# A change to a kernel

A Trainium2 kernel in raw Bass. Each change is traced through the code before it is run; then its result is given, and at the end why.

## The inputs

From the reference program:

~~~python
kernel_name = 'mk_cond_resid_d4_seqx_r4_20ee24'
~~~

The reference program's inputs, by name, type and shape:

~~~text
x: float32 [4, 512, 512]
cond_2048: float32 [4, 512]
L0_cond_W_emb: float32 [512, 1024]
L0_cond_b_emb: float32 [1024]
L0_cond_g_norm: float32 [512]
L0_cond_W_qkv: float32 [512, 1536]
L0_cond_g_q: float32 [32]
L0_cond_g_k: float32 [32]
L0_cond_W_out: float32 [512, 512]
L1_cond_W_ih: float32 [512, 1536]
L1_cond_W_hh: float32 [512, 1536]
L1_cond_b_ih: float32 [1536]
L1_cond_b_hh: float32 [1536]
L3_cond_b: float32 [512]
~~~

## The kernel

This version passes the check below. Parts that the changes do not touch are left out, as marked.

~~~python
import math
import concourse.bass as bass
from concourse import mybir
from contextlib import ExitStack
F32 = mybir.dt.float32
BF16 = mybir.dt.bfloat16
ALU = mybir.AluOpType
ACT = mybir.ActivationFunctionType
AX = mybir.AxisListType
B, T, D, HEADS = 4, 512, 512, 16
P = 128
C = D // P
NG = 4
DH = D // HEADS
TAPS = B
PAD = TAPS - 1
TP = T + PAD
TB = T // P
NI = C * B
EPS = 1e-6
NS = C * B
R_COND, R_GN, R_B3, R_BES, R_BEH, R_BN, R_GQ, R_GK, NR = 0, 4, 5, 6, 7, 8, 9, 10, 11
def build(nc, x, vec, w_emb, w_qk, w_v, w_out, w_rz, w_n, w_hh, b_rz, out):
    with ExitStack() as ctx:
        def sb(name, shape, dt=F32):
            return ctx.enter_context(nc.sbuf_tensor(name, shape, dt))
        def sem(name):
            return ctx.enter_context(nc.semaphore(name))
        ps = ctx.enter_context(nc.psum_tensor("ps", [P, 8 * 512], F32))
        bank = [ps[:, 512 * i:512 * i + 512] for i in range(8)]
        whh = sb("whh", [P, C, 3 * D])
# ... lines 32 to 34 left out
        arena = sb("arena", [P, 36608])
        def at(first, n):
            return arena[:, first:first + n]
        used = [0]
        def take(n):
            used[0] += n
            return at(used[0] - n, n)
        w_all = take(C * 3 * D)
        wqk = w_all[:, 0:8 * D].rearrange("p (c s k n) -> p c s k n", c=C, s=2, k=C)
        wv = w_all[:, 8 * D:12 * D].rearrange("p (k n) -> p k n", k=C)
# ... lines 45 to 55 left out
        NPT = 3
# ... lines 57 to 78 left out
        PQ, PK, SS, OB = 4, 5, 6, 7
# ... lines 80 to 101 left out
        SLOT, RING, HALF = 384, 16, 8
        ring = at(19456, RING * SLOT).rearrange("p (s n) -> p s n", s=RING)
        gi_d = nc.dram_tensor("gi_d", (T // 32, B, 32, 2 * NG, P), F32).ap()
# ... lines 105 to 109 left out
        UNIT = (("n", 0), ("n", 1), (0, 0), (0, 1), ("n", 2), (1, 0), (1, 1), ("n", 3), (2, 0), (2, 1))
        FINAL, LAST_N = (PQ, PK, 0, 1), (SS, OB, PQ, PK)
        def broadcast(v):
            return v.rearrange("(a n) -> a n", a=1).broadcast_to([P, v.shape[0]])
        def gate_of(c):
            return gi_n.rearrange("p (h b c) t -> p h c b t", h=2, c=2)[:, c // 2, c % 2]
        def load_ring(e, half, first, batches=B):
            slots = slice(HALF * half, HALF * half + HALF)
            for g in range(NG):
                e.dma_start(ring[32 * g:32 * g + batches, slots, 0:2 * P],
                            gi_d[first // 32, 0:batches, first % 32:first % 32 + HALF, 2 * g:2 * g + 2, :].rearrange("b t q n -> b t (q n)")
                            ).then_inc(s_ring[half], 16)
        seq2 = at(25600, NI * TP).rearrange("p (i t) -> p i t", i=NI)
        used[0] = 33840
        def tile(shape):
            v = take(math.prod(shape[1:]))
            if len(shape) == 2:
                return v
            if len(shape) == 3:
                return v.rearrange("p (a b) -> p a b", a=shape[1])
            return v.rearrange("p (a b c) -> p a b c", a=shape[1], b=shape[2])
        NH = NI // 2
        HS = 3 * NH
        hb = tile([P, 2, 2, HS + 1])
        trn = tile([P, 2, 2, P])
        trz = tile([P, 2, 64])
        r_d0 = tile([P, 2, 2 * NH])
        pre = tile([P, 2, 2 * NH])
        z_d0 = tile([P, 2, HS])
        prd = tile([P, 8 * NI * 2 * TAPS])
        st = {n: sem(n) for n in ("s_clear", "s_open", "s_h", "s_rn", "s_z", "s_tr", "s_sig", "s_pre",
                                  "s_tanh", "s_seed_rn", "s_seed_z", "s_x3", "s_pool", "s_rzpart", "s_ataken", "s_npart", "s_nfree",
                                  "s_nseed", "s_npair")}
        s_kept = [sem("s_kept0"), sem("s_kept1")]
        s_apair = [sem("s_apair0"), sem("s_apair1")]
        RN, RZ, FA, FN = (0, 1), (2, 3), 4, 5
        N_CLEAR = 8
        def h_of(u, h):
            return hb[:, u, h, 0:HS].rearrange("p (i s) -> p i s", s=3)[:, :, 2]
        def first_rows(e, groups):
            e.wait_ge(g_take, len(UNIT) + 2)
            for g in groups:
                e.dma_start(ring[32 * g + B - 1:32 * g + B, :, 0:2 * P],
                            stg[B - 1][0:RING, 2 * P * g:2 * P * g + 2 * P]).then_inc(s_first, 16)
        def has_v(n):
            return n < 0 or (n % 4 >= 2 and n // 4 + 1 < B)
        def has_out(n):
            return n >= 4 and n % 4 < 2
        def v_of(n, i):
            return n // 4 + 1, 2 * (n % 2) + i
        def out_of(n, i):
            return n // 4 - 1, 2 * (n % 2) + i
        def has_x(n):
            return n in (1, 5, 9)
        def x_products(b):
            return C * min(b + 1, 2) + max(b - 1, 0)
        with nc.Block() as block:
            @block.sync
            def _(e):
                for c in range(0, 2):
                    e.dma_start(seq_cb[:, c, 0, PAD:TP], x[:, c, 0, :]).then_inc(l_x0[c], 16)
                e.dma_start(vecT[:].rearrange("p c r -> p (c r)"), vec).then_inc(l_vec, 16)
                e.wait_ge(l_emb[1], 16)
                for c in range(2):
                    e.dma_start(wqk[:, c].rearrange("p s k n -> p (s k n)"), w_qk[:, c, :]).then_inc(l_qk[c], 16)
                e.dma_start(wv.rearrange("p k n -> p (k n)"), w_v).then_inc(l_v, 16)
                for c in range(2, C):
                    e.dma_start(wqk[:, c].rearrange("p s k n -> p (s k n)"), w_qk[:, c, :]).then_inc(l_qk[c], 16)
                e.dma_start(seq_cb[:, :, 1, PAD:TP], x[:, :, 1, :]).then_inc(l_x[0], 16)
                e.dma_start(wout.rearrange("p k n -> p (k n)"), w_out).then_inc(l_out, 16)
                for b in range(2, B):
                    e.dma_start(seq_cb[:, :, b, PAD:TP], x[:, :, b, :]).then_inc(l_x[b - 1], 16)
                e.dma_start(whh[:].rearrange("p k n -> p (k n)"), w_hh).then_inc(s_whh, 16)
                e.wait_ge(p_v, TB * B)
                e.dma_start(w_all[:, 8 * D:12 * D], w_n).then_inc(s_wn, 16)
                for s in range(2):
                    e.wait_ge(p_proj[s], NS)
                e.dma_start(w_all[:, 0:8 * D], w_rz).then_inc(s_wih, 16)
                for s in range(2):
                    e.wait_ge(d_n[s], NS)
                e.dma_start(bias_rz, broadcast(b_rz[0:2 * D])).then_inc(g_bias, 16)
                e.dma_start(bias_hh, broadcast(b_rz[2 * D:4 * D])).then_inc(g_bias, 16)
                for b in range(B - 1):
                    e.wait_ge(g_take, UNIT.index((b, 1)) + 1)
                    for q in range(P // 32):
                        e.dma_start(gi_d[q, b].rearrange("t j n -> t (j n)"), stg[b][32 * q:32 * q + 32]).then_inc(g_store[b], 16)
                e.wait_ge(g_clear, 1)
                for g in range(NG):
                    v = b_rz[4 * D + P * g:4 * D + P * g + P]
                    e.dma_start(ring[32 * g:32 * g + B, :, 2 * P:SLOT],
                                v.rearrange("(a s n) -> a s n", a=1, s=1).broadcast_to([B, RING, P])).then_inc(s_bhn, 16)
                for b in range(B - 1):
                    e.wait_ge(g_store[b], P // 32 * 16)
                for half in range(2):
                    load_ring(e, half, HALF * half, B - 1)
                e.wait_ge(s_bhn, NG * 16)
                e.wait_ge(s_whh, 16)
                first_rows(e, (0, 1))
            @block.gpsimd
            def _(e):
                def wait(sem_, n):
                    e.wait_ge(sem_, n)
                    e.sem_inc(s_apart, 1)
                def add_shift(b):
                    for c in range(C):
                        wait(d_xn, C * b + c + 1)
                        e.tensor_scalar(xnT[:, c], xnT[:, c], modT[:, 1, c, b:b + 1], 0.0, ALU.add, ALU.add
                                        ).then_inc(g_xn, 1)
                def add_first(n):
                    wait(a_exp, 8 * n + 4)
                    if n:
                        wait(p_sum, n)
                    e.tensor_tensor(acc, pT[:, (4 * n) % NPT], pT[:, (4 * n + 1) % NPT], ALU.add).then_inc(g_acc, 1)
                def add_third(n):
                    wait(g_acc, 3 * n + 1)
                    wait(a_exp, 8 * n + 6)
                    e.tensor_tensor(acc, acc, pT[:, (4 * n + 2) % NPT], ALU.add).then_inc(g_acc, 1)
                def add_last(n):
                    wait(g_acc, 3 * n + 2)
                    wait(a_exp, 8 * n + 8)
                    e.tensor_tensor(acc, acc, pT[:, (4 * n + 3) % NPT], ALU.add).then_inc(g_acc, 1)
                def add_squares(b):
                    wait(a_xsq, C * b + C)
                    e.tensor_tensor(xsq[:, 0:2], xsq[:, 0:2], xsq[:, 2:4], ALU.add).then_inc(g_xsq, 1)
                    wait(g_xsq, 2 * b - 3)
                    e.tensor_tensor(xsq[:, 0], xsq[:, 0], xsq[:, 1], ALU.add).then_inc(g_xsq, 1)
                e.memset(ident[:], 0.0).then_inc(g_const, 1)
                wait(g_const, 1)
                e.affine_select(out=ident[:], in_=ident[:], compare_op=ALU.not_equal, fill=1.0, base=0,
                                pattern=[[-1, P]], channel_multiplier=1).then_inc(g_const, 1)
                e.memset(seq[:, :, 0:PAD], 0.0).then_inc(g_const, 1)
                for n in range(NS):
                    add_first(n)
                    if has_x(n):
                        add_shift(n // 4 + 1)
                    add_third(n)
                    if n and has_x(n + 1):
                        add_squares((n + 1) // 4 + 1)
                    if n + 1 < NS:
                        add_last(n)
            @block.scalar
            def _(e):
                def squares_x(b):
                    if b:
                        e.wait_ge(l_x[b - 1], 16)
                        e.wait_ge(p_xs, x_products(b - 1))
                    for c in range(C):
                        if b == 0:
                            e.wait_ge(l_x0[c], 16)
                        e.activation(xsq[:, c], seq_cb[:, c, b, PAD:TP], ACT.Square).then_inc(a_xsq, 1)
                def rms_x(b):
                    e.wait_ge(p_xs, x_products(b))
                    if b:
                        e.wait_ge(d_xn, C * b)
                    e.activation(rxb, bank[SS], ACT.Ln, bias=eps[:], scale=1.0 / D).then_inc(a_rx, 1)
                    e.wait_ge(a_rx, 2 * b + 1)
                    e.activation(rxb, rxb, ACT.Exp, scale=-0.5).then_inc(a_rx, 1)
                def keep(s, n):
                    e.wait_ge(p_proj[s], n + 1)
                    if n:
                        e.wait_ge(d_n[s], n)
                    e.activation(raw[:, s], bank[PQ + s], ACT.Copy).then_inc(a_raw[s], 1)
                    if n:
                        e.wait_ge(p_norm[s], n)
                    e.activation(sqb[:, s], bank[PQ + s], ACT.Square).then_inc(a_sq[s], 1)
                def rms(s, n):
                    e.wait_ge(p_norm[s], n + 1)
                    e.activation(rnb[:, s], bank[SS], ACT.Ln, bias=eps[:], scale=1.0 / DH).then_inc(a_ln[s], 1)
                    e.wait_ge(a_ln[s], n + 1)
                    e.activation(rnb[:, s], rnb[:, s], ACT.Exp, scale=-0.5).then_inc(a_rn[s], 1)
                def values(n, i):
                    b, t = v_of(n, i)
                    e.wait_ge(p_v, TB * b + t + 1)
                    if b >= 2:
                        e.wait_ge(p_pv, 4 * C * (b - 1))
                    e.activation(v_nat[:, b % 2, t], bank[PQ + i], ACT.Copy).then_inc(a_v, 1)
                def tops(n):
                    e.wait_ge(p_top, n + 1)
                    e.activation(mT[:], bank[SS], ACT.Copy).then_inc(a_top, 1)
                def exponentials(n, j):
                    i = 4 * n + j
                    if i >= NPT:
                        e.wait_ge(p_pv, i - NPT + 1)
                        m, k = divmod(i - NPT, 4)
                        e.wait_ge(g_acc, 3 * m + max(k, 1))
                    for h in range(2):
                        e.wait_ge(p_st, 2 * i + h + 1)
                        e.activation(pT[:, i % NPT, 2 * h:2 * h + 2].rearrange("p g t -> p (g t)"),
                                     ps[:, 1024 * h:1024 * h + 1024], ACT.Exp).then_inc(a_exp, 1)
                def invert(n):
                    e.wait_ge(p_sum, n + 1)
                    if n:
                        e.wait_ge(d_o, n)
                    e.activation(rsum, bank[SS], ACT.Ln).then_inc(a_lsum, 1)
                    e.wait_ge(a_lsum, n + 1)
                    e.activation(rsum, rsum, ACT.Exp, scale=-1.0).then_inc(a_rsum, 1)
# ... lines 306 to 366 left out
                def scale_x(b):
                    e.wait_ge(a_rx, 2 * b + 2)
                    if b:
                        for s in range(2):
                            e.wait_ge(p_proj[s], C * b)
                        e.wait_ge(p_v, TB * b)
                    for c in range(C):
                        e.scalar_tensor_tensor(xnT[:, c], seq_cb[:, c, b, PAD:TP], modT[:, 0, c, b:b + 1], rxb,
                                               ALU.mult, ALU.mult).then_inc(d_xn, 1)
                def norm(s, n):
                    g = (gqs[:], vecT[:, 0, R_GK:R_GK + 1])[s]
                    e.wait_ge(a_rn[s], n + 1)
                    if n >= 3:
                        e.wait_ge(p_st, 8 * (n - 3) + 8)
                    e.scalar_tensor_tensor((qT, kT)[s][:, n % 3], raw[:, s], g, rnb[:, s], ALU.mult, ALU.mult
                                           ).then_inc(d_n[s], 1)
                def maxima(n, j):
                    e.wait_ge(p_s, 4 * n + j + 1)
                    for h in range(2):
                        e.tensor_reduce(top[:, n % 2, NG * j + 2 * h:NG * j + 2 * h + 2],
                                        ps[:, 1024 * h:1024 * h + 1024].rearrange("p (g n) -> p g n", g=2),
                                        AX.X, ALU.max).then_inc(d_max, 1)
                def split(n):
                    m = top[:, n % 2].rearrange("p (t g) -> p t g", t=TB)
                    th = top_h[:].rearrange("p t (g i) -> p t g i", g=NG)
                    e.wait_ge(d_max, 8 * n + 8)
                    if n:
                        e.wait_ge(p_top, n)
                    e.tensor_scalar(th[:, :, :, 0], m, -1.0, None, ALU.mult).then_inc(d_hi, 1)
                    e.wait_ge(d_hi, n + 1)
                    e.scalar_tensor_tensor(th[:, :, :, 1], m, -1.0, th[:, :, :, 0], ALU.mult, ALU.subtract
                                           ).then_inc(d_top, 1)
                def heads_out(n):
                    b, c = divmod(n, C)
                    e.wait_ge(a_rsum, n + 1)
                    if b >= 2:
                        e.wait_ge(p_out, C * (b - 1))
                    e.tensor_tensor(oT[:, b % 2, c], bank[OB], rsum, ALU.mult).then_inc(d_o, 1)
                def add_out(n, i):
                    b, c = out_of(n, i)
                    e.wait_ge(p_out, C * b + c + 1)
                    e.tensor_tensor(seq_cb[:, c, b, PAD:TP], seq_cb[:, c, b, PAD:TP], bank[PQ + i], ALU.add
                                    ).then_inc(d_out, 1)
                def take(u):
                    e.wait_ge(g_unit, u + 1)
                    b, q = UNIT[u]
                    if b == "n":
                        e.tensor_copy(n_early[:, q].rearrange("p b t -> p (b t)"), bank[PQ + u % 2][:, 0:3 * P]
                                      ).then_inc(g_take, 1)
                    else:
                        if b == 2 and q == 0:
                            e.wait_ge(g_store[0], P // 32 * 16)
                        part = slice(D * q, D * q + D)
                        e.tensor_tensor(stg[b][:, part], bank[PQ + u % 2], bias_rz[:, part], ALU.add).then_inc(g_take, 1)
                def sum_biases():
                    e.wait_ge(g_bias, 32)
                    e.tensor_tensor(bias_rz, bias_rz, bias_hh, ALU.add).then_inc(g_sum, 1)
                    e.wait_ge(g_sum, 1)
# ... lines 425 to 525 left out
            def _(e):
                def product(dst, w, v, start, stop):
                    for g in range(NG):
                        rows = slice(32 * g, 32 * g + 32)
                        last = e.matmul(dst[rows], w[:, rows], v, start=start, stop=stop)
                    return last
                def sums_x(b):
                    if b == 0:
                        e.wait_ge(d_const, 4)
                    else:
                        e.wait_ge(a_top, 4 * (b - 1) + 2)
                    if b < 2:
                        for k in range(C):
                            e.wait_ge(a_xsq, C * b + k + 1)
                            product(bank[SS], ones[:], xsq[:, k], k == 0, k == C - 1).then_inc(p_xs, 1)
                    else:
                        e.wait_ge(g_xsq, 2 * b - 2)
                        product(bank[SS], ones[:], xsq[:, 0], True, True).then_inc(p_xs, 1)
# ... lines 544 to 560 left out
                def free(e, m, i, n):
                    if i == 1 and m in (-1, 0):
                        e.wait_ge(a_v, 2 if m else TB)
                    elif m >= -2 and has_v(m):
                        b, t = v_of(m, i)
                        e.wait_ge(a_v, TB * b + t + 1)
                    elif has_out(m):
                        b, c = out_of(m, i)
                        e.wait_ge(d_out, C * b + c + 1)
                    elif n >= 1:
                        e.wait_ge(a_sq[i], n)
# ... lines 572 to 614 left out
                def tile_x(n, i, chunks):
                    if has_v(n):
                        value_tile(n, i, chunks)
                    elif has_out(n):
                        out_tile(n, i, chunks)
# ... lines 620 to 651 left out
                def out_last(c, chunks):
                    for k in chunks:
                        if k == 0 and c < 2:
                            e.wait_ge(g_take, len(UNIT) - 1 + c)
                        if k == 0 and c >= 2:
                            e.wait_ge(a_exp, 8 * NS)
                        if k == C - 1:
                            e.wait_ge(d_o, NS)
                        done = product(bank[FINAL[c]], wout[:, k, P * c:P * c + P], oT[:, (B - 1) % 2, k], k == 0, k == C - 1)
                    if C - 1 in chunks:
                        done.then_inc(p_out, 1)
# ... lines 663 to 675 left out
                def turn_tops(n):
                    if n + 1 < NS:
                        e.wait_ge(a_ln[1], n + 2)
                    else:
                        e.wait_ge(a_lsum, n - 1)
                    e.wait_ge(d_top, n + 1)
                    for t in range(TB):
                        last = product(bank[SS][:, P * t:P * t + P], top_h[:, t], ident_h[:], True, True)
                    last.then_inc(p_top, 1)
# ... lines 685 to 713 left out
                def sums(n):
                    e.wait_ge(a_top, min(n + 2, NS))
                    if has_x(n + 1):
                        e.wait_ge(a_rx, 2 * ((n + 1) // 4 + 1) + 1)
                    e.wait_ge(g_acc, 3 * n + (3 if n + 1 < NS else 2))
                    terms = [acc] if n + 1 < NS else [acc, pT[:, (4 * n + 3) % NPT]]
                    for i, src in enumerate(terms):
                        for g in range(NG):
                            last = e.matmul(bank[SS][32 * g:32 * g + 32], ones[:, 0:32], src[:, g], start=i == 0,
                                            stop=i + 1 == len(terms))
                    last.then_inc(p_sum, 1)
                def weigh_late(n, j):
                    if j >= 2:
                        weigh(n, j - 2)
                    elif n:
                        weigh(n - 1, j + 2)
                        if j:
                            sums(n - 1)
# ... lines 732 to 734 left out
                for k in range(C):
                    e.wait_ge(l_emb[k], 16)
                    for G in range(NG):
                        last = e.matmul(bank[PQ][32 * G:32 * G + B, 0:256], vecT[:, k, 0:B], wemb[:, k, :, G, :],
                                        start=k == 0, stop=k == C - 1)
                last.then_inc(p_emb, 1)
                e.wait_ge(d_turn, 1)
                project(0, 0, range(C))
# ... lines 743 to 816 left out
        AW, NW = 114, 55
        CW = 2 * NW
        RZ_AT = [min(AW * j, 2 * D - AW) for j in range(-(-2 * D // AW))]
        N_AT = [min(a, T - NW) for a in range(P, T, NW)]
        RZ_BLOCKS = [(g, first) for g in range(P // 32, T // 32) for first in RZ_AT]
        N_BLOCKS = [(first, c, b) for first in N_AT for c in range(C) for b in (0, 2)]
        BODIES = 2 * len(N_BLOCKS)
        NRZ = len(RZ_BLOCKS)
# ... lines 825 to 831 left out
        NB, POOL_OPS, END_OPS = 8, 8, 15
# ... lines 833 to 835 left out
        def conv_part(i, held=prd):
            return held[:, wide * i:wide * i + wide].rearrange("p (i s) -> p i s", s=NB)
        def along(v):
            return v.rearrange("p (i s) -> p i s", s=1).broadcast_to([P, NI, NB])
        def conv_product(e, src, k, t, held=prd):
            return e.tensor_tensor(conv_part(k, held), along(tap[:, k]), src[:, :, bass.ds(t + k, NB)], ALU.mult)
        def conv_add(e, dst, a, b, held=prd):
            return e.tensor_tensor(conv_part(dst, held), conv_part(a, held), conv_part(b, held), ALU.add)
        stores = [(P * i, P, 4 * j, 4) for i in range(TB - 1) for j in range(4)]
        stores += [(T - P, 64, 0, NI), (T - 64, 32, 0, NI), (T - 32, 32, 0, NI)]
        def store(e, first, n, item, items):
            if first + n < T:
                e.wait_ge(st["s_pool"], POOL_OPS * ((first + n) // NB) + 2)
            else:
                e.wait_ge(s_end, END_OPS)
                e.wait_ge(st["s_pool"], POOL_OPS * (T // NB - 1) + 2)
            e.dma_start(out[:, item:item + items, first:first + n], seq[:, item:item + items, first:first + n]).then_inc(s_store, 16)
        with nc.Block() as block:
            @block.sync
            def _(e):
# ... lines 856 to 867 left out
                def bring_n(r):
                    first, c, b = N_BLOCKS[r // 2]
                    e.dma_start(n_fixed, wn[:, 2 * (r % 2):2 * (r % 2) + 2, P * c:P * c + P]).then_inc(st["s_npair"], 16)
                    for i in range(2):
                        e.dma_start(n_moving[:, i].rearrange("p (b t) -> p b t", b=2),
                                    seq_cb[:, 2 * (r % 2) + i, b:b + 2, PAD + first:PAD + first + NW]).then_inc(st["s_npair"], 16)
                def keep(q):
                    e.wait_ge(st["s_ataken"], q + 2)
                    g, first = RZ_BLOCKS[q]
                    skip = RZ_AT[-2] + AW - first if first == RZ_AT[-1] else 0
                    rows = gi_d[g].rearrange("b t j n -> (b t) (j n)")
                    e.dma_start(rows[:, first + skip:first + AW], blk[:, q % 2, skip:AW]).then_inc(s_kept[q % 2], 16)
                def next_half(first):
                    if first % 32 == 0 and first >= P:
                        done = len(RZ_AT) * (first // 32 - P // 32 + 1)
                        for i in range(2):
                            e.wait_ge(s_kept[i], 16 * (1 + (done + 1 - i) // 2))
                    e.wait_ge(st["s_seed_z"], 2 * (first - HALF))
                    load_ring(e, first // HALF % 2, first)
                for i in range(2):
# ... lines 888 to 895 left out
                for q in range(T // 4):
# ... lines 897 to 899 left out
                    if q < BODIES:
                        if q + 1 < BODIES:
                            for v in range(2):
                                e.wait_ge(st["s_rzpart"], 2 * q + v + 1)
                                bring_rz(q + 1, v)
                            e.wait_ge(st["s_npart"], q + 1)
                            bring_n(q + 1)
                        if q < NRZ:
                            keep(q)
                    if step > P and step % P in (16, 20, 24, 28):
                        store(e, *stores[4 * (step // P - 1) + (step % P - 16) // 4])
                e.wait_ge(st["s_seed_z"], 2 * T)
                e.sem_inc(s_ring[0], 16 * NG)
                for s in stores[4 * (TB - 1):]:
                    store(e, *s)
                e.wait_ge(s_store, 16 * len(stores))
            @block.vector
            def _(e):
                def step(t, u):
                    def count(v):
                        return v if isinstance(v, int) else e.snap(v)
                    half = (count(2 * t + 1), count(2 * t + 2))
                    h4 = count(2 * t + 4)
                    n_at = (count(6 * t + 2), count(6 * t + 5))
                    now = count(t + PAD)
                    def turn_rn(h):
                        e.wait_ge(st["s_rn"], half[h])
                        for q in range(2):
                            e.transpose(trn[:, h, q].rearrange("p (i c s) -> p c i s", c=2, s=2)[:, :, :, 0],
                                        bank[RN[h]][:, 64 * q:64 * q + 64].rearrange("p (c i) -> p c i", c=2)
                                        ).then_inc(st["s_tr"], 1)
                    def turn_z(h):
                        e.wait_ge(st["s_z"], half[h])
                        e.transpose(trz[:, h].rearrange("p (i c) -> p c i", c=2),
                                    bank[RZ[h]][:, 0:64].rearrange("p (c i) -> p c i", c=2)
                                    ).then_inc(st["s_tr"], 1)
                    def scan_n(h):
                        e.wait_ge(st["s_tr"], n_at[h])
                        e.wait_ge(st["s_sig"], half[h])
                        e.tensor_tensor_scan(pre[:, h], r_d0[:, h], trn[:, h, 1, 0:2 * NH], 0.0,
                                             ALU.mult, ALU.add).then_inc(st["s_pre"], 1)
                    def scan_h(h):
                        e.wait_ge(st["s_tanh"], half[h])
                        e.tensor_tensor_scan(hb[:, 1 - u, h, 0:HS], z_d0[:, h], hb[:, u, h, 1:HS + 1], 0.0,
                                             ALU.mult, ALU.add).then_inc(st["s_h"], 1)
                    turn_rn(0)
                    turn_z(0)
                    scan_n(0)
                    turn_rn(1)
                    scan_h(0)
                    turn_z(1)
                    scan_n(1)
                    scan_h(1)
                    e.wait_ge(st["s_h"], h4)
                    x_now = seq[:, :, bass.ds(now, 1)].rearrange("p (h c b) t -> p h c (b t)", h=2, c=2)
                    e.tensor_tensor(x_now, x_now,
                                    hb[:, 1 - u, :, 0:HS].rearrange("p h (b c s) -> p h c b s", c=2, s=3)[:, :, :, :, 2],
                                    ALU.add).then_inc(st["s_x3"], 1)
                def take_rz(q):
                    e.wait_ge(st["s_rzpart"], 2 * q + 2)
                    if q >= NRZ:
                        e.sem_inc(st["s_ataken"], 1)
                        return
                    first = RZ_BLOCKS[q][1]
                    e.wait_ge(s_kept[q % 2], 16 * (1 + q // 2))
                    e.tensor_tensor(blk[:, q % 2], bank[FA][:, 0:AW], bias_rz[:, first:first + AW], ALU.add
                                    ).then_inc(st["s_ataken"], 1)
                def seed_n(r):
                    if r:
                        e.wait_ge(st["s_nfree"], r)
                    c = N_BLOCKS[r][1]
                    e.tensor_copy(bank[FN][:, 0:CW], vecT[:, c, R_BN:R_BN + 1].broadcast_to([P, CW])).then_inc(st["s_nseed"], 2)
                def take_n(r):
                    first, c, b = N_BLOCKS[r]
                    e.wait_ge(st["s_npart"], 2 * r + 2)
                    e.tensor_copy(gate_of(c)[:, b:b + 2, first:first + NW], bank[FN][:, 0:CW].rearrange("p (b t) -> p b t", b=2)
                                  ).then_inc(st["s_nfree"], 1)
                e.wait_ge(st["s_clear"], N_CLEAR)
                e.sem_inc(st["s_h"], 2)
                e.sem_inc(st["s_ataken"], 1)
# ... lines 980 to 991 left out
                t, done = T - NB, s_end
                e.wait_ge(st["s_pool"], POOL_OPS * (T // NB - 2) + 5)
                e.wait_ge(st["s_x3"], T)
                for src in (seq, seq2):
                    n = 0 if src is seq else 7
                    for k in range(TAPS):
                        conv_product(e, src, k, t, ended).then_inc(done, 1)
                    e.wait_ge(done, n + 2)
                    conv_add(e, 4, 0, 1, ended).then_inc(done, 1)
# ... lines 1001 to 1004 left out
                        e.tensor_tensor(seq2[:, :, t + PAD:T + PAD], conv_part(4, ended), conv_part(5, ended), ALU.add).then_inc(done, 1)
                        e.wait_ge(done, n + 7)
                    else:
                        conv_add(e, 4, 4, 5, ended).then_inc(done, 1)
                        e.wait_ge(done, n + 7)
                        e.tensor_tensor(seq[:, :, t:T], conv_part(4, ended), along(b3x[:]), ALU.add).then_inc(done, 1)
            @block.scalar
            def _(e):
                e.wait_ge(st["s_clear"], N_CLEAR)
                n_in = trn[:, :, 1, 0:2 * NH].rearrange("p h (i s) -> p h i s", s=2)[:, :, :, 1]
                def bring(t):
                    e.activation(n_in, gi_n[:, :, bass.ds(t, 1)].rearrange("p (h i) a -> p h (i a)", h=2), ACT.Copy)
                def seed_rn(h, s):
                    e.activation(bank[RN[h]][:, 0:P].rearrange("p (q n) -> p q n", q=2),
                                 at(19456 + SLOT * s + 64 * h, 512).rearrange("p (q w) -> p q w", q=2)[:, :, 0:64], ACT.Copy).then_inc(st["s_seed_rn"], 1)
                def seed_z(h, s):
                    e.activation(bank[RZ[h]][:, 0:64], ring[:, s, P + 64 * h:P + 64 * h + 64], ACT.Copy
                                 ).then_inc(st["s_seed_z"], 1)
                e.wait_ge(s_ring[0], 16 * NG)
                e.wait_ge(s_first, 16 * NG)
                for h in range(2):
                    seed_rn(h, 0)
                for h in range(2):
                    seed_z(h, 0)
                bring(0)
                with e.Fori(0, T // RING) as it:
                    for v in range(RING):
                        u = v % 2
                        t = it * RING + v
                        s = (v + 1) % RING
                        half = (e.snap(2 * t + 1), e.snap(2 * t + 2))
                        turned = [e.snap(6 * t + i) for i in range(1, 7)]
                        following = e.snap(t + 1)
                        def reset(h):
                            e.wait_ge(st["s_tr"], turned[3 * h])
                            e.activation(r_d0[:, h].rearrange("p (i s) -> p i s", s=2)[:, :, 1],
                                         trn[:, h, 0, 0:2 * NH].rearrange("p (i s) -> p i s", s=2)[:, :, 0],
                                         ACT.Sigmoid).then_inc(st["s_sig"], 1)
                        def update(h):
                            e.wait_ge(st["s_tr"], turned[3 * h + 2])
                            e.activation(z_d0[:, h].rearrange("p (i s) -> p i s", s=3)[:, :, 2], trz[:, h, 0:NH],
                                         ACT.Sigmoid)
                        def new(h):
                            e.wait_ge(st["s_pre"], half[h])
                            e.activation(hb[:, u, h, 1:HS + 1].rearrange("p (i s) -> p i s", s=3)[:, :, 0:3:2],
                                         pre[:, h].rearrange("p (i s) -> p i s", s=2)[:, :, 1:2].broadcast_to([P, NH, 2]),
                                         ACT.Tanh).then_inc(st["s_tanh"], 1)
                        if s % HALF == 0:
                            e.wait_ge(s_ring[s // HALF], (it + (1 if s else 2)) * (16 * NG))
                        reset(0)
                        e.wait_ge(st["s_tr"], turned[1])
                        seed_rn(0, s)
                        update(0)
                        new(0)
                        reset(1)
                        e.wait_ge(st["s_tr"], turned[4])
                        seed_rn(1, s)
                        update(1)
                        new(1)
                        seed_z(0, s)
                        seed_z(1, s)
                        bring(following)
            @block.tensor
            def _(e):
                wv = whh[:].rearrange("p c (q G n) -> p c q G n", q=3, G=NG)
                rn, z = slice(0, 3, 2), slice(1, 2)
                def products(u, dst, gates, h, k2):
                    n = len(range(3)[gates]) * 64
                    for k in (2 * k2, 2 * k2 + 1):
                        hv = h_of(u, k // 2).rearrange("p (b c) -> p b c", c=2)[:, :, k % 2]
                        for G in range(NG):
                            last = e.matmul(bank[dst[h]][32 * G:32 * G + B, 0:n], hv, wv[:, k, gates, G, 64 * h:64 * h + 64],
                                            start=False, stop=k2 == 1 and k == C - 1, skip_group_check=True)
                    return last
                def count(v):
                    return v if isinstance(v, int) else e.snap(v)
                def begin(t, u):
                    half = (count(2 * t + 1), count(2 * t + 2))
                    e.wait_ge(st["s_h"], half[0])
                    e.wait_ge(st["s_seed_rn"], half[0])
                    products(u, RN, rn, 0, 0)
                    e.wait_ge(st["s_seed_rn"], half[1])
                    products(u, RN, rn, 1, 0)
                def end(t, u):
                    half = (count(2 * t + 1), count(2 * t + 2))
                    e.wait_ge(st["s_h"], half[1])
                    products(u, RN, rn, 0, 1).then_inc(st["s_rn"], 1)
                    e.wait_ge(st["s_seed_z"], half[0])
                    products(u, RZ, z, 0, 0)
                    products(u, RZ, z, 0, 1).then_inc(st["s_z"], 1)
                    products(u, RN, rn, 1, 1).then_inc(st["s_rn"], 1)
                    e.wait_ge(st["s_seed_z"], half[1])
                    products(u, RZ, z, 1, 0)
                    products(u, RZ, z, 1, 1).then_inc(st["s_z"], 1)
                def chunk_rz(k, columns):
                    for g in range(NG):
                        rows = slice(32 * g, 32 * g + 32)
                        last = e.matmul(bank[FA][rows, columns], a_fixed[:, k, rows], a_moving[:, k, columns],
                                        start=k == 0, stop=k == C - 1, skip_group_check=True)
                    return last
                def chunk_n(k, columns):
                    for g in range(NG):
                        rows = slice(32 * g, 32 * g + 32)
                        last = e.matmul(bank[FN][rows, columns], n_fixed[:, k, rows], n_moving[:, k, columns],
                                        start=False, stop=k == 1, skip_group_check=True)
                    return last
                def part(v, q):
                    every, first, second = slice(0, AW), slice(0, AW // 2), slice(AW // 2, AW)
                    if v == 0:
                        e.wait_ge(st["s_ataken"], e.snap(q + 1))
                        e.wait_ge(s_apair[0], e.snap(q * 32 + 32))
                        chunk_rz(0, every)
                        chunk_rz(1, first)
                    elif v == 1:
                        chunk_rz(1, second).then_inc(st["s_rzpart"], 1)
                        e.wait_ge(s_apair[1], e.snap(q * 32 + 32))
                        chunk_rz(2, every)
                    elif v == 2:
                        chunk_rz(3, every).then_inc(st["s_rzpart"], 1)
                        e.wait_ge(st["s_nseed"], e.snap(q + 1))
                        e.wait_ge(st["s_npair"], e.snap(q * 48 + 48))
                        chunk_n(0, slice(0, NW))
                    else:
                        chunk_n(0, slice(NW, CW))
                        chunk_n(1, slice(0, CW)).then_inc(st["s_npart"], 1)
                e.wait_ge(st["s_clear"], N_CLEAR)
                begin(0, 0)
                with e.Fori(0, BODIES) as it:
# ... lines 1133 to 1141 left out
            def _(e):
                e.wait_ge(st["s_clear"], N_CLEAR)
                s = st["s_pool"]
                def wait(sem_, n):
                    e.wait_ge(sem_, n)
                    e.sem_inc(s_apart, 1)
                def batch(it, t, finish):
                    def let_in(m):
                        wait(st["s_x3"], it * NB + NB + m)
                    def made(n):
                        wait(s, it * POOL_OPS + n)
                    let_in(0)
                    if finish:
                        made(0)
                        conv_add(e, 6, 6, 7)
                    conv_product(e, seq, 0, t).then_inc(s, 1)
                    let_in(1)
                    if finish:
                        made(1)
                        e.tensor_tensor(seq[:, :, bass.ds(t - NB, NB)], conv_part(6), conv_part(3), ALU.add)
                    conv_product(e, seq, 1, t).then_inc(s, 1)
                    let_in(2)
                    made(2)
                    conv_product(e, seq, 2, t)
                    conv_product(e, seq, 3, t).then_inc(s, 1)
                    let_in(3)
                    made(3)
                    conv_add(e, 4, 0, 1)
                    conv_add(e, 5, 2, 3).then_inc(s, 1)
                    let_in(4)
                    made(4)
                    e.tensor_tensor(seq2[:, :, bass.ds(t + PAD, NB)], conv_part(4), conv_part(5), ALU.add).then_inc(s, 1)
                    let_in(5)
                    made(5)
                    conv_product(e, seq2, 0, t)
                    conv_product(e, seq2, 1, t).then_inc(s, 1)
                    let_in(6)
                    made(6)
                    conv_product(e, seq2, 2, t)
                    e.tensor_tensor(conv_part(6), conv_part(0), along(b3x[:]), ALU.add).then_inc(s, 1)
                    let_in(7)
                    made(7)
                    conv_product(e, seq2, 3, t)
                    conv_add(e, 7, 1, 2).then_inc(s, 1)
                batch(0, 0, False)
                with e.Fori(1, T // NB - 1) as it:
                    batch(it, e.snap(it * NB), True)
                n = POOL_OPS * (T // NB - 1)
                wait(st["s_x3"], T)
                wait(s, n)
                conv_add(e, 6, 6, 7).then_inc(s, 1)
                wait(s, n + 1)
                e.tensor_tensor(seq[:, :, T - 2 * NB:T - NB], conv_part(6), conv_part(3), ALU.add).then_inc(s, 1)
                wait(s, n + 2)
_INS = ['x', 'cond_2048', 'L0_cond_W_emb', 'L0_cond_b_emb', 'L0_cond_g_norm', 'L0_cond_W_qkv', 'L0_cond_g_q',
        'L0_cond_g_k', 'L0_cond_W_out', 'L1_cond_W_ih', 'L1_cond_W_hh', 'L1_cond_b_ih', 'L1_cond_b_hh', 'L3_cond_b']
def kernel(**inputs):
# ... lines 1199 to 1202 left out
    def rows(w):
        return w.reshape(C, P, -1).transpose(1, 0, 2)
    def by_group(w):
        return w.reshape(-1, w.shape[-1] // D, C, NG, DH).transpose(0, 1, 3, 2, 4).reshape(w.shape)
    def rz_blocks(w):
        return by_group(w).reshape(-1, 2, NG, P).transpose(0, 2, 1, 3).reshape(w.shape)
    def by_feature(v):
        return v.reshape(C, P).T
    def by_head(g):
        return np.broadcast_to(np.tile(g, NG)[:, None], (P, C))
# ... lines 1213 to 1231 left out
    for name, a in laid.items():
        a = np.ascontiguousarray(a)
        arrays[f"in_{name}"] = a
        args.append(nc.dram_tensor(f"in_{name}", a.shape, mybir.dt.from_np(a.dtype), kind="ExternalInput").ap())
    args.append(nc.dram_tensor("out_0", (P, NI, T), F32, kind="ExternalOutput").ap())
# ... lines 1237 to 1240 left out
~~~

## The check

Each version is built for the chip and then run in the instruction-level simulator with its race detector on. The run must end, and the outputs must be finite and agree with the reference within bounds. A version can fail by a data race, a semaphore race, a deadlock, NaN or inf, wrong values, a read of memory that it has not written, or a refusal by the build. The simulator fills memory that was never written with NaN and refuses most reads of bytes that still belong to an earlier tile.

## Change 1, to the kernel above

~~~diff
--- before.py
+++ after.py
@@ -137,12 +137,15 @@
         pre = tile([P, 2, 2 * NH])
         z_d0 = tile([P, 2, HS])
         prd = tile([P, 8 * NI * 2 * TAPS])
-        st = {n: sem(n) for n in ("s_clear", "s_open", "s_h", "s_rn", "s_z", "s_tr", "s_sig", "s_pre",
-                                  "s_tanh", "s_seed_rn", "s_seed_z", "s_x3", "s_pool", "s_rzpart", "s_ataken", "s_npart", "s_nfree",
-                                  "s_nseed", "s_npair")}
+        st = {n: sem(n) for n in ("s_clear", "s_h", "s_r0", "s_rz", "s_z1", "s_n", "s_tr", "s_tz", "s_tn", "s_sig", "s_zs", "s_pre",
+                                  "s_tanh", "s_seed_r", "s_seed_z", "s_seed_n", "s_x3", "s_pool", "s_rzpart", "s_ataken",
+                                  "s_npart", "s_nfree", "s_nseed", "s_npair")}
         s_kept = [sem("s_kept0"), sem("s_kept1")]
         s_apair = [sem("s_apair0"), sem("s_apair1")]
-        RN, RZ, FA, FN = (0, 1), (2, 3), 4, 5
+        FA, FN = 4, 5
+        gate_r = (bank[0][:, 0:64], bank[1][:, 0:64])
+        gate_n = (bank[6][:, 0:64], bank[2][:, 0:64])
+        gate_z = (bank[1][:, 64:128], bank[3][:, 0:64])
         N_CLEAR = 8
         def h_of(u, h):
             return hb[:, u, h, 0:HS].rearrange("p (i s) -> p i s", s=3)[:, :, 2]
@@ -920,35 +923,37 @@
                         return v if isinstance(v, int) else e.snap(v)
                     half = (count(2 * t + 1), count(2 * t + 2))
                     h4 = count(2 * t + 4)
-                    n_at = (count(6 * t + 2), count(6 * t + 5))
                     now = count(t + PAD)
-                    def turn_rn(h):
-                        e.wait_ge(st["s_rn"], half[h])
-                        for q in range(2):
-                            e.transpose(trn[:, h, q].rearrange("p (i c s) -> p c i s", c=2, s=2)[:, :, :, 0],
-                                        bank[RN[h]][:, 64 * q:64 * q + 64].rearrange("p (c i) -> p c i", c=2)
-                                        ).then_inc(st["s_tr"], 1)
+                    def turn(dst, src):
+                        return e.transpose(dst, src.rearrange("p (c i) -> p c i", c=2))
+                    def turn_r(h):
+                        e.wait_ge(st[("s_r0", "s_rz")[h]], count(t + 1))
+                        turn(trn[:, h, 0].rearrange("p (i c s) -> p c i s", c=2, s=2)[:, :, :, 0], gate_r[h]).then_inc(st["s_tr"], 1)
+                    def turn_n(h):
+                        e.wait_ge(st["s_n"], half[h])
+                        turn(trn[:, h, 1].rearrange("p (i c s) -> p c i s", c=2, s=2)[:, :, :, 0], gate_n[h]).then_inc(st["s_tn"], 1)
                     def turn_z(h):
-                        e.wait_ge(st["s_z"], half[h])
-                        e.transpose(trz[:, h].rearrange("p (i c) -> p c i", c=2),
-                                    bank[RZ[h]][:, 0:64].rearrange("p (c i) -> p c i", c=2)
-                                    ).then_inc(st["s_tr"], 1)
+                        e.wait_ge(st[("s_rz", "s_z1")[h]], count(t + 1))
+                        turn(trz[:, h].rearrange("p (i c) -> p c i", c=2), gate_z[h]).then_inc(st["s_tz"], 1)
                     def scan_n(h):
-                        e.wait_ge(st["s_tr"], n_at[h])
                         e.wait_ge(st["s_sig"], half[h])
+                        e.wait_ge(st["s_tn"], half[h])
                         e.tensor_tensor_scan(pre[:, h], r_d0[:, h], trn[:, h, 1, 0:2 * NH], 0.0,
                                              ALU.mult, ALU.add).then_inc(st["s_pre"], 1)
                     def scan_h(h):
+                        e.wait_ge(st["s_zs"], half[h])
                         e.wait_ge(st["s_tanh"], half[h])
                         e.tensor_tensor_scan(hb[:, 1 - u, h, 0:HS], z_d0[:, h], hb[:, u, h, 1:HS + 1], 0.0,
                                              ALU.mult, ALU.add).then_inc(st["s_h"], 1)
-                    turn_rn(0)
+                    turn_r(0)
+                    turn_n(0)
+                    scan_n(0)
                     turn_z(0)
-                    scan_n(0)
-                    turn_rn(1)
+                    turn_r(1)
+                    turn_n(1)
                     scan_h(0)
+                    scan_n(1)
                     turn_z(1)
-                    scan_n(1)
                     scan_h(1)
                     e.wait_ge(st["s_h"], h4)
                     x_now = seq[:, :, bass.ds(now, 1)].rearrange("p (h c b) t -> p h c (b t)", h=2, c=2)
@@ -1014,17 +1019,20 @@
                 n_in = trn[:, :, 1, 0:2 * NH].rearrange("p h (i s) -> p h i s", s=2)[:, :, :, 1]
                 def bring(t):
                     e.activation(n_in, gi_n[:, :, bass.ds(t, 1)].rearrange("p (h i) a -> p h (i a)", h=2), ACT.Copy)
-                def seed_rn(h, s):
-                    e.activation(bank[RN[h]][:, 0:P].rearrange("p (q n) -> p q n", q=2),
-                                 at(19456 + SLOT * s + 64 * h, 512).rearrange("p (q w) -> p q w", q=2)[:, :, 0:64], ACT.Copy).then_inc(st["s_seed_rn"], 1)
+                def seed(gate, part, h, s):
+                    first = P * part + 64 * h
+                    return e.activation(gate[h], ring[:, s, first:first + 64], ACT.Copy)
+                def seed_r(h, s):
+                    seed(gate_r, 0, h, s).then_inc(st["s_seed_r"], 1)
                 def seed_z(h, s):
-                    e.activation(bank[RZ[h]][:, 0:64], ring[:, s, P + 64 * h:P + 64 * h + 64], ACT.Copy
-                                 ).then_inc(st["s_seed_z"], 1)
+                    seed(gate_z, 1, h, s).then_inc(st["s_seed_z"], 1)
+                def seed_n(h, s):
+                    seed(gate_n, 2, h, s).then_inc(st["s_seed_n"], 1)
                 e.wait_ge(s_ring[0], 16 * NG)
                 e.wait_ge(s_first, 16 * NG)
                 for h in range(2):
-                    seed_rn(h, 0)
-                for h in range(2):
+                    seed_r(h, 0)
+                    seed_n(h, 0)
                     seed_z(h, 0)
                 bring(0)
                 with e.Fori(0, T // RING) as it:
@@ -1033,17 +1041,16 @@
                         t = it * RING + v
                         s = (v + 1) % RING
                         half = (e.snap(2 * t + 1), e.snap(2 * t + 2))
-                        turned = [e.snap(6 * t + i) for i in range(1, 7)]
                         following = e.snap(t + 1)
                         def reset(h):
-                            e.wait_ge(st["s_tr"], turned[3 * h])
+                            e.wait_ge(st["s_tr"], half[h])
                             e.activation(r_d0[:, h].rearrange("p (i s) -> p i s", s=2)[:, :, 1],
                                          trn[:, h, 0, 0:2 * NH].rearrange("p (i s) -> p i s", s=2)[:, :, 0],
                                          ACT.Sigmoid).then_inc(st["s_sig"], 1)
                         def update(h):
-                            e.wait_ge(st["s_tr"], turned[3 * h + 2])
+                            e.wait_ge(st["s_tz"], half[h])
                             e.activation(z_d0[:, h].rearrange("p (i s) -> p i s", s=3)[:, :, 2], trz[:, h, 0:NH],
-                                         ACT.Sigmoid)
+                                         ACT.Sigmoid).then_inc(st["s_zs"], 1)
                         def new(h):
                             e.wait_ge(st["s_pre"], half[h])
                             e.activation(hb[:, u, h, 1:HS + 1].rearrange("p (i s) -> p i s", s=3)[:, :, 0:3:2],
@@ -1052,50 +1059,61 @@
                         if s % HALF == 0:
                             e.wait_ge(s_ring[s // HALF], (it + (1 if s else 2)) * (16 * NG))
                         reset(0)
-                        e.wait_ge(st["s_tr"], turned[1])
-                        seed_rn(0, s)
+                        seed_r(0, s)
+                        new(0)
                         update(0)
-                        new(0)
                         reset(1)
-                        e.wait_ge(st["s_tr"], turned[4])
-                        seed_rn(1, s)
+                        e.wait_ge(st["s_tn"], half[0])
+                        seed_n(0, s)
+                        seed_z(0, s)
+                        seed_r(1, s)
+                        new(1)
                         update(1)
-                        new(1)
-                        seed_z(0, s)
+                        bring(following)
+                        e.wait_ge(st["s_tn"], half[1])
+                        seed_n(1, s)
                         seed_z(1, s)
-                        bring(following)
             @block.tensor
             def _(e):
                 wv = whh[:].rearrange("p c (q G n) -> p c q G n", q=3, G=NG)
-                rn, z = slice(0, 3, 2), slice(1, 2)
-                def products(u, dst, gates, h, k2):
-                    n = len(range(3)[gates]) * 64
+                def weights(k, G, parts):
+                    if parts == "r1 z0":
+                        first = P * G + 64
+                        return whh[:, k, first:first + 2 * (D - 64)].rearrange("p (q n) -> p q n", q=2)[:, :, 0:64]
+                    gate, h = "rzn".index(parts[0]), int(parts[1])
+                    return wv[:, k, gate, G, 64 * h:64 * h + 64]
+                def products(u, dst, parts, k2, stop):
                     for k in (2 * k2, 2 * k2 + 1):
                         hv = h_of(u, k // 2).rearrange("p (b c) -> p b c", c=2)[:, :, k % 2]
                         for G in range(NG):
-                            last = e.matmul(bank[dst[h]][32 * G:32 * G + B, 0:n], hv, wv[:, k, gates, G, 64 * h:64 * h + 64],
-                                            start=False, stop=k2 == 1 and k == C - 1, skip_group_check=True)
+                            last = e.matmul(dst[32 * G:32 * G + B], hv, weights(k, G, parts),
+                                            start=False, stop=stop and k % 2 == 1, skip_group_check=True)
                     return last
                 def count(v):
                     return v if isinstance(v, int) else e.snap(v)
                 def begin(t, u):
                     half = (count(2 * t + 1), count(2 * t + 2))
                     e.wait_ge(st["s_h"], half[0])
-                    e.wait_ge(st["s_seed_rn"], half[0])
-                    products(u, RN, rn, 0, 0)
-                    e.wait_ge(st["s_seed_rn"], half[1])
-                    products(u, RN, rn, 1, 0)
+                    e.wait_ge(st["s_seed_r"], half[0])
+                    products(u, gate_r[0], "r0", 0, False)
+                    e.wait_ge(st["s_seed_n"], half[0])
+                    products(u, gate_n[0], "n0", 0, False)
+                    e.wait_ge(st["s_seed_r"], half[1])
+                    e.wait_ge(st["s_seed_z"], half[0])
+                    products(u, bank[1][:, 0:128], "r1 z0", 0, False)
                 def end(t, u):
                     half = (count(2 * t + 1), count(2 * t + 2))
                     e.wait_ge(st["s_h"], half[1])
-                    products(u, RN, rn, 0, 1).then_inc(st["s_rn"], 1)
-                    e.wait_ge(st["s_seed_z"], half[0])
-                    products(u, RZ, z, 0, 0)
-                    products(u, RZ, z, 0, 1).then_inc(st["s_z"], 1)
-                    products(u, RN, rn, 1, 1).then_inc(st["s_rn"], 1)
+                    products(u, gate_r[0], "r0", 1, True).then_inc(st["s_r0"], 1)
+                    products(u, gate_n[0], "n0", 1, True).then_inc(st["s_n"], 1)
+                    products(u, gate_r[1], "r1", 1, True)
+                    products(u, gate_z[0], "z0", 1, True).then_inc(st["s_rz"], 1)
+                    e.wait_ge(st["s_seed_n"], half[1])
+                    products(u, gate_n[1], "n1", 0, False)
+                    products(u, gate_n[1], "n1", 1, True).then_inc(st["s_n"], 1)
                     e.wait_ge(st["s_seed_z"], half[1])
-                    products(u, RZ, z, 1, 0)
-                    products(u, RZ, z, 1, 1).then_inc(st["s_z"], 1)
+                    products(u, gate_z[1], "z1", 0, False)
+                    products(u, gate_z[1], "z1", 1, True).then_inc(st["s_z1"], 1)
                 def chunk_rz(k, columns):
                     for g in range(NG):
                         rows = slice(32 * g, 32 * g + 32)
~~~

### Trace

1. Hunks in order.
- Semaphores: `s_open`, `s_rn`, `s_z`, `s_seed_rn` go; `s_r0`, `s_rz`, `s_z1`, `s_n`, `s_tz`, `s_tn`, `s_zs`, `s_seed_r`, `s_seed_n` come (19 names become 23). `RN`, `RZ` go; `gate_r` = (bank 0 cols 0:64, bank 1 cols 0:64), `gate_n` = (bank 6, bank 2), `gate_z` = (bank 1 cols 64:128, bank 3). `N_CLEAR = 8` stays.
- Vector `step`: one transpose per gate; new order r0, n0, scan_n0, z0, r1, n1, scan_h0, scan_n1, z1, scan_h1; `scan_h` gains a wait on `s_zs`.
- Scalar: `seed_r`, `seed_z`, `seed_n` copy 64 ring columns at `P * part + 64 * h`; prologue and loop reordered; `update` increments `s_zs`.
- Tensor: `weights`, a new `products`, a joint "r1 z0" matmul into `bank[1][:, 0:128]`, new waits and increments.

2. Do removed names survive? `s_open`, `RN`, `RZ` appear in no printed line afterwards. `s_open`, `RN`, `RZ` aside, lines 425-525, 743-816, 825-831, 833-835, 856-867, 980-991 and 1133-1141 are left out; any priming of banks or clearing there is unseen.

3. Counts per step t. PE: `s_r0`, `s_rz`, `s_z1` +1, `s_n` +2. Vector waits `t + 1` on the first three and `half[h]` on `s_n`: t=0 gives 1, 1, 1 and 1, 2; t=511 gives 512 and 1023, 1024. `s_tr`, `s_tn`, `s_tz`, `s_sig`, `s_zs`, `s_tanh`, `s_pre` each get +2 in the order h=0, h=1, each from one engine, waited at 2t+1, 2t+2. Seeds: the prologue brings each seed semaphore to 2; step t brings it to 2t+4, which `begin(t+1)` and `end(t+1)` need as 2t+3, 2t+4. `s_seed_z` ends at 2T+2 as before, so the sync waits `2 * (first - HALF)` and `2 * T` are reached. All counts agree.

4. Deadlock? Step 0: PE `begin` and `end` run on prologue seeds and `s_h` = 2. Vector `turn_r(0)`; scalar `reset(0)`, `seed_r(0)`; vector `turn_n(0)`, `scan_n(0)`; scalar `new(0)`; vector `turn_z(0)`, `turn_r(1)`; scalar `update(0)`, `reset(1)`; vector `turn_n(1)`, `scan_h(0)` (`s_zs` 1, `s_tanh` 1), `scan_n(1)` (`s_sig` 2), `turn_z(1)`; scalar `new(1)`, `update(1)`; vector `scan_h(1)`. No wait points backwards. `begin(1)` needs `s_seed_r` 4 and `s_seed_z` 3, both issued before `new(1)`. Step 256 and step 511 have the same shape.

5. Weights for "r1 z0". `first = P * G + 64`, span 2·448 = 896, q=2 gives stride 448. q=0 is 128G+64 (r, half 1); q=1 is 128G+512 (z, half 0). G=3 ends at 448+896 = 1344 ≤ 1536. Output columns 0:64 are `gate_r[1]`, 64:128 are `gate_z[0]`. `end` adds k=2,3 to each separately. Seeds: part 0 r, part 1 z, part 2 the `2 * P:SLOT` bias; the largest end is 256+64+64 = 384 = `SLOT`. Indices are right.

6. Is any PSUM bank touched by two engines at once? The Trainium skill, "PSUM — Partial Sum Buffer", states that two engines in one bank and quadrant collide even on disjoint columns.
- Bank 0: `seed_r(0)` follows the `s_tr` ≥ 2t+1 wait in `reset(0)`; PE waits `s_seed_r`.
- Bank 6: `seed_n(0)` follows `wait_ge(s_tn, half[0])`; PE waits `s_seed_n`.
- Bank 2: `seed_n(1)` follows `wait_ge(s_tn, half[1])`.
- Bank 3: `seed_z(1)` follows the `s_tz` ≥ 2t+2 wait in `update(1)`.
- Bank 1: both vector reads wait `s_rz`, raised by the last "z0" matmul; the Trainium skill, "TensorE: Matmul & The Clock Gate", states that matmuls end in program order, so the "r1" ones are covered. `seed_z(0)` and `seed_r(1)` come after `update(0)` (`s_tz` ≥ 2t+1) and `reset(1)` (`s_tr` ≥ 2t+2), so both reads are complete. PE waits both seeds before "r1 z0".
No collision remains among these.

7. Does accumulation onto a seed hold in bank 6, new to this loop? All matmuls have `start=False`, so they add only where the written-bit is set. Bank 6 is `SS`. Its printed writers: `sums` writes four quadrants with `start=i == 0` over `src[:, g]`; for n=15 the second term adds with the flag clear. `turn_tops` writes columns 128t.. with `start=True` four times, leaving only 384:512 set. Which is last? `sums(n)` waits `a_top` ≥ min(n+2, 16), and `a_top` 16 needs `p_top` 16, so `sums(15)` follows the last `turn_tops`. `invert` treats `bank[SS]` as a whole 512-column result, so `sums(15)` sets columns 0:64 in every quadrant. `LAST_N = (SS, OB, PQ, PK)` points to a later writer in `gates_last`, which is left out; a group starting at column 0 with 64 or more columns would also leave the bits set. Bank 1 columns 64:128 were used the same way under `RN`, and `FINAL` writes the full bank 1 in `out_last`.

8. Does `bring(following)` overwrite `n_in` too early? It writes the odd elements of `trn[:, :, 1]`, read by `scan_n(0)` and `scan_n(1)` of step t. It follows `new(1)`, whose wait `s_pre` ≥ 2t+2 covers both scans.

9. Is the `bring` write ordered before `scan_n(h)` of step t+1? It has no increment. `scan_n(0)` waits `s_sig` ≥ 2t+3, raised on completion of the later scalar `reset(0)`. Also `seed_n(1)` increments after it. The PSUM page calls the scalar queue strict FIFO but warns that an increment on a trailing nop is not a completion signal; this one is engine-attached on a later activation. The chain is the increment on `reset(0)`, with `seed_n(1)` and `seed_z(1)` lying between; the Trainium skill does not say outright that a later scalar completion implies the earlier one.

10. Overwrites in SBUF across steps.
- `trn[:, 0, 0]` by `turn_r(0)` at t+1, read by `reset(0)` at t: vector passed `s_sig` ≥ 2t+1 in `scan_n(0)`. Same for h=1.
- `trz[:, h]`: vector passed `s_zs` in `scan_h(h)` at t; the new wait closes this and the read of `z_d0`, since `update` now follows `new`.
- `r_d0` by `reset(h)` at t+1: scalar passed `s_pre` in `new(h)` at t.
- `z_d0` by `update(h)` at t+1 against `scan_h(h)` at t: `s_tz` comes from a transpose issued after `wait_ge(s_h, h4)`.
- `trn[:, h, 1]` evens by `turn_n(h)` at t+1 and `pre`: ordered through `s_pre`, `s_tanh`, then the vector wait.
- `hb` by `new(h)` against PE reads of `h_of(u)`: `new` writes slot elements 1+3i and 3+3i, PE reads 2+3i, so they are disjoint. `scan_h` writes `hb[:, 1 - u]`, last read by PE at t-1, covered by the vector wait on `s_z1` in that step.

11. Ring reload. `next_half(first)` waits `s_seed_z` ≥ 2(first-8)... for first=16 that is 16, reached by `seed_z(1, 7)` at t=6, the seed of slot 7. It must cover all reads of slots 0-7 columns 0:256. In each step `seed_z(1)` is now the last instruction, after `seed_r(1)` and `seed_z(0)`; `seed_n` reads columns the reload leaves alone. In the prologue `seed_z(1, 0)` is also the last seed. This closes on the scalar queue's order.

12. Legality: fp32 scalar writes to PSUM, vector transposes from PSUM with the earlier shape, matmul outputs of 64 or 128 columns inside one bank. Four more semaphores; the total cannot be formed, but growth is small. Five snaps fewer on scalar.

13. Weighing. No printed line gives a race, miscount or cycle. The riskiest new access is the shared bank 1, closed by `wait_ge(s_tz, half[0])` in `update(0)` and `wait_ge(s_tr, half[1])` in `reset(1)` ahead of both seeds. The residual risk is the written-bit state of bank 6 after unseen writers, which would give wrong values. The forecast is a pass.

Verdict before the run: it passes the check (chance of passing: 72 in 100).

### Result

The version passed the check.

## Why change 1 passed

A near version failed with a data race:

~~~text
PsumBankConflict: PSUM bank conflict (core 0): DVE READ(ps) and the earlier PE WRITE(ps) both use PSUM bank 0, partitions 0-31, and nothing orders them: the earlier instruction is PE instruction #2841 and engine DVE is only synchronized with PE instructions through #2836.
Prior Instruction I-21499 :  PE Matmult out=[dt.float32@ps_set+64:[[4096, 4], [1, 64]]] in=[dt.float32@whh_set+5632:[[6144, 128], [1, 64]], dt.float32@arena_set+33870:[[36608, 128], [6, 4]]] start_tensor_calc=False stop_tensor_calc=True tile_size=(128, 32) tile_position=(0, 0) 
[cut]
~~~

From that version to this one (the hunks that bear on the fault; 7 others are left out):

~~~diff
--- before.py
+++ after.py
@@ -145,5 +145,5 @@
         FA, FN = 4, 5
         gate_r = (bank[0][:, 0:64], bank[1][:, 0:64])
-        gate_n = (bank[0][:, 64:128], bank[2][:, 0:64])
+        gate_n = (bank[6][:, 0:64], bank[2][:, 0:64])
         gate_z = (bank[1][:, 64:128], bank[3][:, 0:64])
         N_CLEAR = 8
@@ -928,5 +928,5 @@
                         return e.transpose(dst, src.rearrange("p (c i) -> p c i", c=2))
                     def turn_r(h):
-                        e.wait_ge(st["s_r"], half[h])
+                        e.wait_ge(st[("s_r0", "s_rz")[h]], count(t + 1))
                         turn(trn[:, h, 0].rearrange("p (i c s) -> p c i s", c=2, s=2)[:, :, :, 0], gate_r[h]).then_inc(st["s_tr"], 1)
                     def turn_n(h):
@@ -1106,8 +1105,8 @@
                     half = (count(2 * t + 1), count(2 * t + 2))
                     e.wait_ge(st["s_h"], half[1])
-                    products(u, gate_r[0], "r0", 1, True).then_inc(st["s_r"], 1)
+                    products(u, gate_r[0], "r0", 1, True).then_inc(st["s_r0"], 1)
                     products(u, gate_n[0], "n0", 1, True).then_inc(st["s_n"], 1)
-                    products(u, gate_r[1], "r1", 1, True).then_inc(st["s_r"], 1)
-                    products(u, gate_z[0], "z0", 1, True).then_inc(st["s_z"], 1)
+                    products(u, gate_r[1], "r1", 1, True)
+                    products(u, gate_z[0], "z0", 1, True).then_inc(st["s_rz"], 1)
                     e.wait_ge(st["s_seed_n"], half[1])
                     products(u, gate_n[1], "n1", 0, False)
~~~

The riskiest place is a vector transpose out of a PSUM bank while TensorE still writes that bank. The rule comes from the Trainium skill, "PSUM — Partial Sum Buffer": two engines in one bank and quadrant collide even on disjoint columns. The message applies the same rule.

The near version had `gate_n = (bank[0][:, 64:128], ...)`. `turn_r(0)` waited only for the "r0" matmuls, and the "n0" matmuls followed into bank 0. The message's write fits: `ps_set+64` starts at column 64 of bank 0 and is 64 columns wide, and `whh_set+5632` = 3·1536 + 1024 is k=3, gate n, G=0. That is the fifth "n0" matmul in `end`, matching #2841 against #2836. The reader is cut from the message and is likely `turn_r(0)`.

Now `gate_n[0]` is `bank[6][:, 0:64]`, so no matmul enters bank 0 after `s_r0` until `begin` passes `s_seed_r`. That seed follows the `s_tr` wait in `reset(0)`.

Bank 1 stays shared, but "r1" no longer increments, and `turn_r(1)` waits on `s_rz`, raised after "z0". The near version's earlier release there looks like the same fault (not run). In the original kernel one matmul wrote r and n together, so `s_rn` covered the bank.

The simulator pass settles nothing about the chip.

The trace in hindsight. Step 6 decided it, with the bank rule and the `s_rz` argument for bank 1. For banks 0 and 6 it tested only the seeds, never the vector read against later matmuls, where the near version failed.

False steps:
- Step 1, "19 names become 23": 19 − 4 + 9 = 24.
- Step 7, "Its printed writers": the list omits `sums_x`, which also writes `bank[SS]`. Its last call precedes `sums(8)` through the `a_rx` wait, so the conclusion stands.
- Step 12, "Four more semaphores": five.
- Step 12, "Five snaps fewer": `range(1, 7)` is six.

Steps 2 and 7 rested on left-out lines (`gates_last`, clearing), step 7 partly on a guess. The result settles, for the simulator only, bank 6's written-bits (step 7) and the ordering of `bring` (step 9); it also settles the semaphore total (step 12).

To carry over. When a change moves accumulators between PSUM banks or splits one completion semaphore into several, check each vector read: the waits ahead of it must cover the last matmul into that bank and quadrant that TensorE does not hold back until the read is complete, not only the last into its own columns.
